# A change to a kernel

A Trainium2 kernel in raw Bass. Each change is traced through the code before it is run; then its result is given, and at the end why.

## The inputs

From the reference program:

~~~python
kernel_name = 'mk_cond_resid_d4_seqx_r4_e3e60c'
~~~

The reference program's inputs, by name, type and shape:

~~~text
x: float32 [8, 256, 1024]
itok_B_0_4: int32 [8]
condB_codebook: float32 [8]
itok_B_0_2: int32 [8]
itok_B_0_7: int32 [8]
L0_cond_weight: float32 [1024, 1024]
L0_cond_lora_A: float32 [5, 1024, 32]
L0_cond_lora_B_w: float32 [1024, 32]
L1_cond_weight: float32 [1024, 1024]
L1_cond_scale_log: float32 [1024, 8, 1]
L1_cond_lora_A: float32 [64, 1024]
L1_cond_lora_B: float32 [1024, 64]
L2_cond_W: float32 [1024, 1024]
L2_cond_lora_A: float32 [5, 1024, 32]
L2_cond_lora_B_w: float32 [1024, 32]
L3_cond_W: float32 [1024, 1024]
L3_cond_Wr: float32 [8, 1024]
L3_cond_A: float32 [8, 16, 1024]
L3_cond_B: float32 [8, 1024, 16]
~~~

## The kernel

This version passes the check below. Parts that the changes do not touch are left out, as marked.

~~~python
from contextlib import ExitStack
from math import factorial
import concourse.bass as bass
from concourse import mybir
ALU = mybir.AluOpType
ACT = mybir.ActivationFunctionType
AX = mybir.AxisListType
F32 = mybir.dt.float32
F32R = mybir.dt.float32r
I32 = mybir.dt.int32
U32 = mybir.dt.uint32
P = 128
LOG2E = 1.4426950408889634
LN2_HIGH = 0.693359375
LN2_LOW = -2.12194440054690583e-4
ROUND = 1.5 * (1 << 23)
EXP_TERMS = 8
EXP_LOW, EXP_HIGH = -87.0, 88.0
BANK = 512
class Chain:
    def __init__(self, eng, sem):
        self.eng, self.sem, self.n = eng, sem, 0
    def __call__(self, instruction):
        instruction.then_inc(self.sem, 1)
        self.n = self.n + 1
        self.eng.wait_ge(self.sem, self.n)
def build(nc, x, lab0, codebook, lab2, lab7, W0, A0, B0, W1, scale_log, A1, B1, W2, A2, B2, W3, Wr, A3, B3, out):
    BATCH, SEQ, D = x.shape
    LABELS, _, R = A0.shape
    R1 = A1.shape[0]
    E, RE, _ = A3.shape
    ER = E * RE
    KT = D // P
    G1 = scale_log.shape[1]
    LEVELS = codebook.shape[0]
    TILES = BATCH * SEQ // P
    PER_BATCH = SEQ // P
    C_H, C_LOGIT, C_LOW2 = D, D + ER, D + ER + E
    C_ALL = C_LOW2 + LABELS * R
    NR = ER + E
    assert (D, PER_BATCH, D // G1, ER, KT, LEVELS, R1, R) == (1024, 2, P, P, 8, 8, 64, 32)
    C_A = D + R
    PASSES = 3 * KT + 2
    B2_PASS, U_PASS = KT - 1, 3 * KT + 1
    HALF = KT // 2
    OFF = 2 * R
    SEL = (0, OFF + C_LOW2)
    W_TILE = C_LOW2 + 2 * R
    PART = W_TILE // 3
    Q = 32
    QUARTERS = P // Q
    SEL_PITCH = OFF + C_LOW2 + 2 * R
    def thirds(width):
        part = -(-width // 6) * 2
        return [(n * part, min(width, (n + 1) * part)) for n in range(3)]
    def pass_of(t):
        return t if t < B2_PASS else t + 1
    def splits(t):
        return t + 1 if t <= 2 * KT else t + 2
    with ExitStack() as ctx:
        def sb(name, shape, dt=F32):
            return ctx.enter_context(nc.sbuf_tensor(name, shape, dt))
        def sem(name):
            return ctx.enter_context(nc.semaphore(name))
        ident = sb("ident", [P, P])
        bp = sb("bp", [2 * R, C_ALL])
        bs = sb("bs", [P, KT, 2 * R], F32R)
        scale, rscale = sb("scale", [P, KT, G1]), sb("rscale", [P, KT, G1])
        exp_t, exp_n = sb("exp_t", [P, 2, KT, G1]), sb("exp_n", [P, KT, G1], I32)
        book = sb("book", [P, LEVELS])
        steps = sb("steps", [P, LEVELS])
        thr = sb("thr", [P, LEVELS])
        tmp8 = sb("tmp8", [P, 2 * LEVELS])
        labi = sb("labi", [1, 2 * BATCH], I32)
        labf = sb("labf", [1, 4 * BATCH])
        labu = sb("labu", [1, 2 * BATCH], I32)
        lab7i = sb("lab7i", [P, BATCH], I32)
        lab7f = sb("lab7f", [P, BATCH])
        iota_i = sb("iota_i", [P, E], I32)
        iota_f = sb("iota_f", [P, E])
        bias7 = sb("bias7", [P, BATCH, E])
        def place(name, at, shape, dt=F32):
            with ExitStack() as spot:
                if at:
                    spot.enter_context(nc.sbuf_tensor(f"{name}_at", [P, at // 4], F32))
                return spot.enter_context(nc.sbuf_tensor(name, shape, dt))
        T_LO = 42240
        hg_hi, hg_lo = place("hg_hi", 0, [P, KT, C_LOW2], F32R), place("hg_lo", T_LO, [P, KT, C_LOW2], F32R)
        w0_raw = place("w0_raw", T_LO, [P, KT, C_LOW2])
        hc_hi, hc_lo = place("hc_hi", 0, [P, KT, C_ALL], F32R), place("hc_lo", T_LO, [P, KT, C_ALL], F32R)
        h_hi, h_lo = place("h_hi", 0, [P, KT, SEL_PITCH], F32R), place("h_lo", T_LO, [P, KT, SEL_PITCH], F32R)
        q = place("q", 37120, [P, KT, P])
        ldelta = [place("ldelta0", T_LO + 37120, [P, D]), place("ldelta1", 196608, [P, D])]
        g = place("g", 84480, [P, KT, C_LOW2])
        cres = place("cres", 84480, [P, KT, C_ALL])
        a_hi, a_lo = place("a_hi", 121600, [P, D], F32R), place("a_lo", 125696, [P, D], F32R)
        bst = place("bst", 129792, [P, D], F32R)
        qtmp = place("qtmp", 133888, [P, KT, P])
        w_hi, w_lo = place("w_hi", 137984, [P, 2, KT, P], F32R), place("w_lo", 146176, [P, 2, KT, P], F32R)
        w_st = place("w_st", 154368, [P, 2, KT, P])
        a2_raw = place("a2_raw", 154368, [P, KT, LABELS * R])
        a_t = place("a_t", 162816, [P, KT, C_A])
        a0_raw = place("a0_raw", 154368, [P, KT, LABELS * R])
        low_hi = place("low_hi", 154368, [P, KT, LABELS * R], F32R)
        tsel_h, tsel_l = place("tsel_h", 159488, [P, 2, P], F32R), place("tsel_l", 160512, [P, 2, P], F32R)
        a0_hi = place("a0_hi", 126720, [P, KT, LABELS * R], F32R)
        a0_lo = place("a0_lo", 131840, [P, KT, LABELS * R], F32R)
        low_lo = place("low_lo", 162816, [P, KT, LABELS * R], F32R)
        x_st = place("x_st", 167936, [P, 2, D])
        xt = place("xt", 176128, [P, KT, P])[:]
        xt_hi, xt_lo = place("xt_hi", 180224, [P, 2, KT, P], F32R), place("xt_lo", 188416, [P, 2, KT, P], F32R)
        b3_raw = place("b3_raw", 196608, [P, KT, E, RE])
        b3_hi, b3_lo = place("b3_hi", 137984, [P, D], F32R), place("b3_lo", 146176, [P, D], F32R)
        vb_hi, vb_lo = place("vb_hi", 92672, [P, C_LOW2], F32R), place("vb_lo", 97312, [P, C_LOW2], F32R)
# ... lines 115 to 121 left out
        top_i = place("top_i", 114880, [P, 8], U32)
        def row(n, rows=slice(0, P), width=D):
            return a_t[rows, n, 0:width]
        a3_st, wr_st, b1_st, b2_st, a1_st = row(6), row(7, slice(0, E)), row(5), row(4, width=KT * R), row(3)
        b1_dup = b1_st.rearrange("p (k u r) -> p k u r", k=KT, u=2)
        b2_raw = b2_st.rearrange("p (k r) -> p k r", k=KT)
        acc = ctx.enter_context(nc.psum_tensor("acc", [P, 2, 3 * BANK], F32))
        aux = ctx.enter_context(nc.psum_tensor("aux", [P, 2 * BANK], F32))
        def in_banks(slot, h, c0, c1):
            lead = (OFF, 0)[h]
            for bank in range(3):
                a, b = max(c0, bank * PART - lead), min(c1, (bank + 1) * PART - lead)
                if a < b:
                    at = bank * BANK + a + lead - bank * PART
                    yield acc[:, slot, at:at + b - a], a, b
        def in_bank(slot, h, c0, c1):
            (where, _, _), = in_banks(slot, h, c0, c1)
            return where
        def v_columns(slot):
            return acc[:, slot, 0:2 * R] if slot == 0 else in_bank(slot, 1, C_LOW2, W_TILE)
        w3_in = [sem(f"w3_in{k}") for k in range(KT)]
        small_in, tables_in, a3_in, a2_in = sem("small_in"), sem("tables_in"), sem("a3_in"), sem("a2_in")
# ... lines 144 to 163 left out
        w_split = sem("w_split")
# ... lines 165 to 170 left out
        ld_ready = sem("ld_ready")
        ld_eye = sem("ld_eye")
        v_ready = sem("v_ready")
        n_ready = sem("n_ready")
        w1e_done = sem("w1e_done")
# ... lines 176 to 182 left out
        zeroed, eyed = sem("zeroed"), sem("eyed")
# ... lines 184 to 197 left out
        GLINKS = 10
        WARM, BRIDGE = 14, 16
        SELS = 4
        x_rows = x.rearrange("b s d -> (b s) d")
        out_rows = out.rearrange("b s d -> (b s) d")
        def slices(w):
            return w.rearrange("(k p) i -> p k i", p=P)
        WRITTEN = (tuple(range(KT)), tuple(range(KT)), tuple(reversed(range(KT))), tuple(range(KT)))
        def table_count(stage, k):
            return KT * stage + WRITTEN[stage].index(k) + 1
        def read_order(p):
            if p == 2 * KT:
                return tuple(reversed(range(KT)))
            if p == 2 * KT + 1:
                return tuple(reversed(range(KT - 1))) + (KT - 1,)
            return tuple(range(KT))
        def wait_used(eng, p, k):
            at = read_order(p).index(k)
            if at < KT - 1:
                eng.wait_ge(h_used, (KT - 1) * p + at + 1)
            else:
                eng.wait_ge(acc_done, p + 1)
        def a_block(m, ks=slice(0, KT)):
            return a_t[:, ks, 0:D].rearrange("p k (a f) -> p k a f", a=QUARTERS)[:, :, :, bass.ds(m * Q, Q)]
        def quartered(w):
            return w.rearrange("p k (a q) -> p k a q", a=QUARTERS)
        def tile_schedule(eng, tile):
            tile(0, 0, 0, False, True)
            tile(1, 0, 1, True, True)
            with eng.Fori(1, BATCH - 1) as b:
                for h in range(2):
                    tile(b * 2 + h, b, h, True, True)
            tile(TILES - 2, BATCH - 1, 0, True, True)
            tile(TILES - 1, BATCH - 1, 1, True, False)
            tile(TILES, BATCH, 0, True, None)
        a3_tiles = [(k, min(KT, k + 3)) for k in range(0, KT, 3)]
        def w3_at(k):
            return acc[:, 1, 0:D] if k % 2 else aux[:, :]
        def a3_at(bank, k0, k1):
            return acc[:, min(bank, 1), 2 * BANK:2 * BANK + (k1 - k0) * NR].rearrange("p (k c) -> p k c", k=k1 - k0)
        block = ctx.enter_context(nc.Block())
        @block.sync
        def _(sp):
            for h in range(2):
                sp.sem_inc(out_done[h], 32)
            def load_w2(t):
                if t >= 2:
                    sp.wait_ge(w_split, splits(t - 2))
                sp.dma_start(w_st[:, t % 2], slices(W2)[:, :, t * P:(t + 1) * P]).then_inc(w_in[t % 2], 16)
            def load_w1(n):
                sp.dma_start(row(n), W1[n * P:(n + 1) * P, :]).then_inc(w1_in[n], 16)
            for k in range(KT):
                sp.dma_start(g[:, :, k * P:(k + 1) * P], slices(W3)[:, :, k * P:(k + 1) * P]).then_inc(w3_in[k], 16)
# ... lines 251 to 257 left out
            for u in range(2):
                sp.dma_start(b1_dup[:, :, u], B1.rearrange("(k p) r -> p k r", p=P)).then_inc(lora_in, 16)
                sp.dma_start(row(3, slice(u * R1, (u + 1) * R1)), A1).then_inc(lora_in, 16)
            load_w1(0)
            load_w1(1)
# ... lines 263 to 281 left out
            load_w1(7)
            sp.wait_ge(w_split, splits(KT - 1))
            for l in range(LABELS):
                sp.dma_start(a2_raw[:, :, l * R:(l + 1) * R], A2[l].rearrange("(k p) r -> p k r", p=P)).then_inc(a2_in, 16)
            for k in range(KT):
                wait_used(sp, KT, k)
                sp.dma_start(w0_raw[:, k, 0:D], W0[k * P:(k + 1) * P, :]).then_inc(w0_in[k], 16)
                sp.dma_start(w0_raw[:, k, D:C_A], B0[k * P:(k + 1) * P, :]).then_inc(w0_in[k], 16)
            sp.wait_ge(w1e_done, KT)
            for e in range(E):
                sp.dma_start(b3_raw[:, :, e], B3[e].rearrange("(k p) r -> p k r", p=P)).then_inc(b3_in, 16)
            sp.wait_ge(a2_done, KT)
            for l in range(LABELS):
                for a in range(QUARTERS):
                    sp.dma_start(a0_raw[a * Q:(a + 1) * Q, :, l * R:(l + 1) * R],
                                 A0[l].rearrange("(a k q) r -> a q k r", a=QUARTERS, q=Q)[a]).then_inc(a0_in, 16)
            sp.wait_ge(w_split, splits(3 * KT - 1))
            sp.wait_ge(u_done, 1)
            def load_x(h, row):
                for a in range(QUARTERS):
                    f0 = a * (D // QUARTERS)
                    sp.dma_start(x_st[a * Q:(a + 1) * Q, h].rearrange("r (c f) -> r c f", c=QUARTERS),
                                 x_rows[bass.ds(row, P), f0:f0 + D // QUARTERS].rearrange("(c r) f -> r c f", r=Q)
                                 ).then_inc(x_in[h], 16)
            for t in range(2):
                load_x(t, t * P)
            BANK_2 = [list(in_banks(h, h, 0, D))[2][1] for h in range(2)]
            def tile_io(t, h, load, store):
                if load:
                    sp.wait_ge(x_tr, t * 2 + 2)
                    load_x(h, t * P + 2 * P)
                if store:
                    for bank in range(2):
                        sp.wait_ge(o_act[bank], t + 1)
                    c = BANK_2[h]
                    sp.dma_start(out_rows[bass.ds(t * P, P), 0:c], out_sb[:, h, 0:c]).then_inc(out_done[h], 16)
                    sp.wait_ge(o_dve, t + 1)
                    sp.dma_start(out_rows[bass.ds(t * P, P), c:D], out_sb[:, h, c:D]).then_inc(out_done[h], 16)
# ... lines 320 to 326 left out
            for t in range(TILES - 4, TILES):
                tile_io(t, t % 2, False, True)
            for h in range(2):
                sp.wait_ge(out_done[h], 32 * (TILES // 2 + 1))
        @block.gpsimd
        def _(pool):
            def add_eye(tile, m):
                return pool.tensor_tensor(tile[:, m, :], tile[:, m, :], ident[:], ALU.add)
            pool.memset(ident[:], 0.0).then_inc(made, 1)
            pool.wait_ge(made, 1)
            pool.affine_select(out=ident[:], in_=ident[:], compare_op=ALU.not_equal, fill=1.0, base=0,
                               pattern=[[-1, P]], channel_multiplier=1).then_inc(made, 1)
            pool.iota(iota_i[:], pattern=[[1, E]], base=0, channel_multiplier=0).then_inc(made, 1)
            pool.wait_ge(made, 3)
            pool.memset(a_lo[R1:2 * R1].bitcast(F32), 0.0).then_inc(a1_zero, 1)
            pool.wait_ge(a1_zero, 1)
            def eye_w2(t):
                pool.wait_ge(w_in[t % 2], 16 * (t // 2 + 1))
                add_eye(w_st[:, t % 2], t).then_inc(w_eye, 1)
            def eye_delta(n):
                pool.wait_ge(v_ready, n + 1)
                at = ldelta[n % 2][:, n * P:(n + 1) * P]
                pool.tensor_tensor(at, at, ident[:], ALU.add).then_inc(ld_eye, 1)
            def eye_w0(k):
                pool.wait_ge(w0_in[k], 32)
                at = w0_raw[:, k, k * P:(k + 1) * P]
                pool.tensor_tensor(at, at, ident[:], ALU.add).then_inc(w0_eye, 1)
            for k in range(KT):
                pool.wait_ge(w3_in[k], 16)
                add_eye(g[:, :, k * P:(k + 1) * P], k).then_inc(w3_eye, 1)
                if k == 0:
                    eye_w2(0)
            eye_w2(1)
            for n in range(4):
                eye_w2(n + 2)
                eye_delta(n)
            eye_w2(6)
            eye_w2(7)
            eye_delta(4)
            for k in range(KT):
                eye_w0(k)
            for n in (5, 6, 7):
                eye_delta(n)
            def label(which, b):
                return pool.value_load(labu[0:1, bass.ds(b + which * BATCH, 1)], min_val=0, max_val=LABELS - 1)
            def select(h, c, label_, parts):
                for dst, src in zip((h_hi, h_lo), parts):
                    pool.tensor_copy(dst[:, :, SEL[h] + c:SEL[h] + c + R],
                                     src[:, :, bass.ds(label_ * R, R)]).then_inc(sel_ready, 1)
            def select_both(h, l0, l2):
                select(h, 0, l0, (a0_hi, a0_lo))
                select(h, R, l2, (low_hi, low_lo))
            def twice(ap, rows):
                return ap.unsqueeze(1).to_broadcast([rows, 2, ap.shape[-1]])
            def mixer(l2, h):
                for ts, c, rows in ((tsel_h, c_hi, P), (tsel_l, c_lo, 2 * R)):
                    pool.tensor_copy(ts[0:rows, h].rearrange("p (u c) -> p u c", u=2)[:, :, R:2 * R],
                                     twice(c[0:rows, bass.ds(l2 * R, R)], rows)).then_inc(tsel_ready, 1)
            pool.wait_ge(w_split, splits(KT - 1))
            for n, ts in enumerate((tsel_h, tsel_l)):
                pool.memset(ts[:].bitcast(F32), 0.0).then_inc(zeroed, 1)
            pool.wait_ge(zeroed, 2)
            for n, (h, rows) in enumerate(((0, slice(0, 2 * R)), (1, slice(0, 2 * R)), (0, slice(2 * R, P)),
                                           (1, slice(2 * R, P)))):
                pool.tensor_copy(tsel_h[rows, h].rearrange("p (u c) -> p u c", u=2),
                                 twice(ident[rows, rows], 2 * R)).then_inc(eyed, 1)
                pool.wait_ge(eyed, n + 1)
            pool.wait_ge(tables, 2)
            first_l0, first_l2 = label(0, 0), label(1, 0)
            pool.wait_ge(a0_done, 1)
            pool.wait_ge(acc_done, PASSES)
            select(0, 0, first_l0, (a0_hi, a0_lo))
            pool.wait_ge(low_done, 1)
            select(0, R, first_l2, (low_hi, low_lo))
            pool.wait_ge(h_ready, 4 * KT)
            select_both(1, first_l0, first_l2)
            pool.wait_ge(vb_done, 5)
            for h in range(2):
                mixer(first_l2, h)
            with pool.Fori(1, BATCH) as b:
# ... lines 407 to 415 left out
        def _(act):
            act.sem_inc(acc_free, 2)
            def w_high(t, src, dst=None):
                dst = w_hi[:, t % 2] if dst is None else dst
                act.copy(dst, src).then_inc(w_hi_done, 1)
            def w2_high(t):
                act.wait_ge(w_eye, t + 1)
                w_high(t, w_st[:, t % 2])
            for k in range(KT):
                act.wait_ge(w3_t, k + 1)
                act.copy(hg_hi[:, k, 0:D], w3_at(k)).then_inc(split_hi, 1)
                if k == 0:
                    w2_high(0)
                if k in (0, 1):
                    act.wait_ge(a3_t, k + 1)
                    for bank in ((0, 1), (2,))[k]:
                        k0, k1 = a3_tiles[bank]
                        act.copy(hg_hi[:, k0:k1, C_H:C_LOW2], a3_at(bank, k0, k1)).then_inc(a3_hd, 1)
            w2_high(1)
            act.wait_ge(lora_in, 64)
            act.copy(a_hi[:], a1_st).then_inc(a1_hd, 1)
            act.wait_ge(b1_t, 1)
            act.mul(bst[:], aux[:, :], 0.5).then_inc(b1_hd, 1)
            act.wait_ge(small_in, 64)
            act.mul(bs[:, :, 0:R], b2_raw, 0.5).then_inc(b2_hd, 1)
            def copy_delta(n):
                act.wait_ge(ld_done, n + 1)
                if n >= 2:
                    act.wait_ge(w1e_done, n - 1)
                act.copy(ldelta[n % 2][:], aux[:, :]).then_inc(ld_ready, 1)
            def normalise(n):
                act.wait_ge(v_ready, n + 1)
                act.wait_ge(tables, 1)
                for gr in range(G1):
                    at = a_t[:, n, gr * P:(gr + 1) * P]
                    act.activation(at, at, ACT.Copy, scale=rscale[:, n, gr:gr + 1]).then_inc(n_ready, 1)
            def evacuate(dst, slot, row0, rows, width):
                parts = thirds(width)
                part = parts[0][1]
                banks = acc[row0:row0 + rows, slot, :].rearrange("p (n c) -> p n c", n=3)
                even = 3 if width == 3 * part else 2
                last = act.copy(dst[:, 0:even * part].rearrange("p (n c) -> p n c", n=even), banks[:, 0:even, 0:part])
                if even == 2:
                    last.then_inc(acc_part, 1)
                    last = act.copy(dst[:, 2 * part:width], banks[:, 2, 0:width - 2 * part])
                last.then_inc(acc_free, 1)
            def w2_step(t):
                act.wait_ge(acc_done, pass_of(t - 2) + 1)
                w2_high(t)
            def w1_high(n):
                act.wait_ge(w1_t, n + 1)
                act.wait_ge(acc_done, pass_of(KT + n - 2) + 1)
                w_high(n, aux[:, :].rearrange("p (k o) -> p k o", k=KT))
            def out_g(m):
                p = pass_of(m)
                act.wait_ge(acc_done, p + 1)
                evacuate(g[:, m, :], p % 2, 0, P, C_LOW2)
            def out_a(n):
                p = pass_of(KT + n)
                act.wait_ge(acc_done, p + 1)
                evacuate(a_t[:, n, :], p % 2, 0, P, C_A)
            def w0_high(k):
                act.wait_ge(w0_eye, k + 1)
                wait_used(act, KT, k)
                act.copy(hg_hi[:, k, 0:C_A], w0_raw[:, k, 0:C_A]).then_inc(split_hi, 1)
            copy_delta(0)
            w2_step(2)
            out_g(0)
            normalise(0)
            copy_delta(1)
            w2_step(3)
            out_g(1)
            normalise(1)
            copy_delta(2)
            w2_step(4)
            out_g(2)
            w2_step(5)
            out_g(3)
            normalise(2)
            copy_delta(3)
            w2_step(6)
            out_g(4)
            normalise(3)
            copy_delta(4)
            w2_step(7)
            out_g(5)
            out_g(6)
            normalise(4)
            copy_delta(5)
            act.wait_ge(acc_done, B2_PASS + 1)
            evacuate(bp[R:2 * R, :], B2_PASS % 2, 0, R, C_LOW2)
            w1_high(0)
            for k in range(6):
                w0_high(k)
            out_g(7)
            for k in range(6, KT):
                w0_high(k)
            w1_high(1)
            normalise(5)
            copy_delta(6)
            out_a(0)
            w1_high(2)
            out_a(1)
            w1_high(3)
            normalise(6)
            copy_delta(7)
            out_a(2)
            w1_high(4)
            out_a(3)
            normalise(7)
            w1_high(5)
            out_a(4)
            w1_high(6)
            out_a(5)
            w1_high(7)
            out_a(6)
            def a_high(t):
                act.wait_ge(acc_done, t)
                w_high(t, a_block(t - 2 * KT), quartered(w_hi[:, t % 2]))
            act.wait_ge(acc_done, 2 * KT)
            act.wait_ge(acc_free, 2 + 2 * KT)
            w_high(0, a_block(0, slice(0, KT - 1)), quartered(w_hi[:, 0, 0:KT - 1]))
            act.wait_ge(acc_part, KT + 1)
            act.wait_ge(a2_in, 16 * LABELS)
            act.wait_ge(w1e_done, KT)
            for k in WRITTEN[2]:
                wait_used(act, 2 * KT, k)
                act.copy(hc_hi[:, k, 0:C_LOW2], g[:, k, :]).then_inc(split_hi, 1)
                act.copy(hc_hi[:, k, C_LOW2:], a2_raw[:, k, :]).then_inc(a2_hd, 1)
            out_a(7)
            act.wait_ge(acc_free, 2 + 2 * KT + 1)
            w_high(0, a_block(0, slice(KT - 1, KT)), quartered(w_hi[:, 0, KT - 1:KT]))
            act.mul(bs[:, :, 0:R], a_t[:, :, D:C_A], 0.5).then_inc(u_hd, 1)
            a_high(2 * KT + 1)
            def out_c(m, slot):
                evacuate(cres[:, m, :], slot, 0, P, C_ALL)
            with act.Fori(0, KT // 2 - 1) as i:
                for h in range(2):
# ... lines 554 to 557 left out
            act.wait_ge(a0_in, 16 * LABELS * QUARTERS)
            act.copy(a0_hi[:], a0_raw[:]).then_inc(a0_hd, 1)
            act.wait_ge(acc_done, 3 * KT)
            out_c(6, 1)
            act.wait_ge(b3_t, 1)
            act.copy(b3_hi[:], aux[:, :]).then_inc(b3_hd, 1)
            def x_high(t, h, half):
                act.wait_ge(x_tr, t * 2 + (half + 1))
                ks = slice(half * HALF, (half + 1) * HALF)
                act.copy(xt_hi[:, h, ks, :], xt[:, ks, :]).then_inc(x_hd, 1)
            x_high(0, 0, 0)
            x_high(0, 0, 1)
            act.wait_ge(acc_done, 3 * KT + 1)
            out_c(7, 0)
            act.wait_ge(acc_free, 2 + 3 * KT + 1)
            act.copy(low_hi[:], cres[:, :, C_LOW2:]).then_inc(low_hd, 1)
            for k in WRITTEN[3]:
                wait_used(act, U_PASS, k)
                act.copy(h_hi[:, k, OFF:OFF + C_LOW2], cres[:, k, 0:C_LOW2]).then_inc(split_hi, 1)
            act.wait_ge(acc_done, PASSES)
            evacuate(bp[0:R, :], 1, R, R, C_ALL)
            def split_bp():
                act.wait_ge(bp_added, 2)
                act.wait_ge(h_ready, 4 * KT)
                for half in range(2):
                    act.copy(c_hi[half * 2 * R:half * 2 * R + R, :], bp[0:R, C_LOW2:C_ALL]).then_inc(vb_hd, 1)
                for half in range(2):
                    act.copy(vb_hi[half * 2 * R:(half + 1) * 2 * R, :], bp[:, 0:C_LOW2]).then_inc(vb_hd, 1)
            def tile(t, b, h, finish, ahead):
                if finish:
                    act.wait_ge(v_tr, t)
                    act.copy(vt[:], aux[:, BANK:BANK + P]).then_inc(v_hd, 1)
                if ahead:
                    if finish:
                        act.wait_ge(main_done, t)
                    x_high(t + 1, 1 - h, 0)
                if finish:
                    act.wait_ge(mix_done, t)
                    act.copy(vm[:], aux[:, BANK + P:BANK + 2 * P]).then_inc(m_hd, 1)
                    act.wait_ge(d_ready, t)
                    act.activation(gate[:, 24:25], gate[:, 25:26], ACT.Exp).then_inc(e_ready, 1)
# ... lines 599 to 602 left out
                if finish:
                    act.wait_ge(g_tr, t)
                    act.copy(hgt_h[:], aux[:, BANK + 2 * P:BANK + 3 * P]).then_inc(g_hd, 1)
                    act.wait_ge(out_done[1 - h], (b + h) * 32)
                    for bank, (where, c0, c1) in enumerate(list(in_banks(1 - h, 1 - h, 0, D))[:2]):
                        act.wait_ge(o_done, t * 3 + (bank - 2))
                        act.copy(out_sb[:, 1 - h, c0:c1], where).then_inc(o_act[bank], 1)
            tile_schedule(act, tile)
        @block.vector
        def _(dve):
            link = Chain(dve, dve_chain)
            def w_low(t, src, count, dst=None, high=None):
                dst, high = (w_lo[:, t % 2], w_hi[:, t % 2]) if dst is None else (dst, high)
                dve.wait_ge(w_hi_done, count)
                dve.tensor_tensor(dst, src, high.bitcast(F32), ALU.subtract).then_inc(w_split, 1)
            def w2_low(t):
                w_low(t, w_st[:, t % 2], t + 1)
# ... lines 620 to 643 left out
            link(dve.tensor_scalar(book[:], book[:], tmp8[:, 10:11], None, ALU.mult))
            link(dve.tensor_tensor(thr[:, 0:7], book[:, 0:7], book[:, 1:8], ALU.add))
            link(dve.tensor_scalar(thr[:, 0:7], thr[:, 0:7], 0.5, None, ALU.mult))
            link(dve.tensor_tensor(steps[:, 0:7], book[:, 1:8], book[:, 0:7], ALU.subtract))
            def th(j):
                return thr[:, j:j + 1]
            link(dve.tensor_tensor(th(1), th(1), th(3), ALU.min))
            link(dve.tensor_tensor(th(5), th(5), th(3), ALU.max))
            link(dve.tensor_tensor(th(0), th(0), th(1), ALU.min))
            link(dve.tensor_tensor(th(6), th(6), th(5), ALU.max))
            link(dve.tensor_scalar(th(2), th(2), th(1), th(3), ALU.max, ALU.min))
            link(dve.tensor_scalar(th(4), th(4), th(3), th(5), ALU.max, ALU.min))
            xs, n_f, r_, p_ = scale[:], rscale[:], exp_t[:, 0], exp_t[:, 1]
            link(dve.tensor_scalar(xs, xs, EXP_LOW, EXP_HIGH, ALU.max, ALU.min))
            link(dve.tensor_scalar(n_f, xs, LOG2E, ROUND, ALU.mult, ALU.add))
            link(dve.tensor_scalar(n_f, n_f, ROUND, None, ALU.subtract))
            link(dve.scalar_tensor_tensor(out=r_, in0=n_f, scalar=-LN2_HIGH, in1=xs, op0=ALU.mult, op1=ALU.add))
            link(dve.scalar_tensor_tensor(out=r_, in0=n_f, scalar=-LN2_LOW, in1=r_, op0=ALU.mult, op1=ALU.add))
            link(dve.tensor_scalar(p_, r_, 1.0 / factorial(EXP_TERMS), None, ALU.mult))
            for d in range(EXP_TERMS - 1, 0, -1):
                link(dve.scalar_tensor_tensor(out=p_, in0=p_, scalar=1.0 / factorial(d), in1=r_,
                                              op0=ALU.add, op1=ALU.mult))
            link(dve.tensor_scalar(p_, p_, 1.0, None, ALU.add))
            link(dve.tensor_scalar(n_f, n_f, 127.0, float(1 << 23), ALU.add, ALU.mult))
            link(dve.tensor_copy(exp_n[:], n_f))
            link(dve.tensor_tensor(xs, p_, exp_n[:].bitcast(F32), ALU.mult))
            dve.reciprocal(rscale[:], xs).then_inc(tables, 1)
            def labels():
# ... lines 672 to 674 left out
                link(dve.tensor_scalar(labf[:, nb:], labf[:, 0:nb], 0.0, float(LABELS), ALU.is_lt, ALU.mult))
                link(dve.tensor_tensor(labf[:, 0:nb], labf[:, 0:nb], labf[:, nb:], ALU.add))
                link(dve.tensor_scalar(labf[:, 0:nb], labf[:, 0:nb], 0.0, LABELS - 1.0, ALU.max, ALU.min))
                dve.tensor_copy(labu[:], labf[:, 0:nb]).then_inc(tables, 1)
                dve.wait_ge(made, 3)
                link(dve.tensor_copy(iota_f[:], iota_i[:]))
                link(dve.tensor_copy(lab7f[:], lab7i[:]))
                for b in range(BATCH):
                    last = dve.tensor_scalar(bias7[:, b, :], iota_f[:], lab7f[:, b:b + 1], 5.0, ALU.is_equal, ALU.mult)
                link(last)
            def split_b2():
                dve.wait_ge(b2_hd, 1)
                dve.scalar_tensor_tensor(out=bs[:, :, R:], in0=b2_raw, scalar=0.5, in1=bs[:, :, 0:R].bitcast(F32),
                                         op0=ALU.mult, op1=ALU.subtract).then_inc(b2_done, 1)
            def quantise(x, part, steps_=None):
                n = a_t[:, x, 0:D].rearrange("p (k i) -> p k i", k=KT)
                if part == 0:
                    dve.wait_ge(n_ready, G1 * (x + 1))
                    link(dve.tensor_scalar(q[:], n, th(0), steps[:, 0:1], ALU.is_gt, ALU.mult))
                for j in steps_ or ((1, 2), (3, 4), (5, 6))[part]:
                    link(dve.tensor_scalar(qtmp[:], n, th(j), steps[:, j:j + 1], ALU.is_gt, ALU.mult))
                    link(dve.tensor_tensor(q[:], q[:], qtmp[:], ALU.add))
                if part == 2:
                    link(dve.scalar_tensor_tensor(out=n, in0=q[:], scalar=book[:, 0:1],
                                                  in1=scale[:, x, :].unsqueeze(2).to_broadcast([P, KT, P]),
                                                  op0=ALU.add, op1=ALU.mult))
                    dve.wait_ge(ld_eye, x + 1)
                    dve.tensor_tensor(row(x), row(x), ldelta[x % 2][:], ALU.add).then_inc(w1e_done, 1)
            def add_delta(x):
                dve.wait_ge(w1_in[x], 16)
                dve.wait_ge(ld_ready, x + 1)
                dve.tensor_tensor(row(x), row(x), ldelta[x % 2][:], ALU.add).then_inc(v_ready, 1)
            def add_bp(rows, slot, psum_rows, width):
                for bank, (c0, c1) in enumerate(thirds(width)):
                    last = dve.tensor_tensor(bp[rows, c0:c1], acc[psum_rows, slot, bank * BANK:bank * BANK + c1 - c0],
                                             bp[rows, c0:c1], ALU.add)
                    if bank < 2:
                        last.then_inc(bp_part, 1)
                last.then_inc(bp_added, 1)
            def w1_low(n):
                w_low(n, aux[:, :].rearrange("p (k o) -> p k o", k=KT), KT + n + 1)
            def w0_low(k):
                dve.wait_ge(split_hi, KT + k + 1)
                dve.tensor_tensor(hg_lo[:, k, 0:C_A], w0_raw[:, k, 0:C_A], hg_hi[:, k, 0:C_A].bitcast(F32),
                                  ALU.subtract).then_inc(h_ready, 1)
            w2_low(2)
            add_delta(0)
            split_b2()
            quantise(0, 0)
            quantise(0, 1)
            w2_low(3)
            add_delta(1)
            quantise(0, 2)
# ... lines 728 to 745 left out
            dve.wait_ge(acc_part, B2_PASS + 1)
            add_bp(slice(R, 2 * R), B2_PASS % 2, slice(R, 2 * R), C_LOW2)
            w1_low(0)
            w0_low(0)
# ... lines 750 to 776 left out
            def a_low(ks, count):
                w_low(0, a_block(0, ks), count, quartered(w_lo[:, 0, ks]), quartered(w_hi[:, 0, ks]))
# ... lines 779 to 798 left out
            dve.wait_ge(b3_hd, 1)
            dve.tensor_tensor(b3_lo[:], aux[:, :], b3_hi[:].bitcast(F32), ALU.subtract).then_inc(b3_done, 1)
            def x_turn(t, h, half, load):
                dve.wait_ge(x_in[h], 16 * QUARTERS * load)
                if not isinstance(t, int) or t:
                    dve.wait_ge(x_hd, t * 2 + (half - 1))
                    dve.wait_ge(x_split, t * 2 + (half - 1))
                dve.sem_inc(x_seen, 1)
                ks = slice(half * HALF, (half + 1) * HALF)
                dve.transpose(xt.rearrange("p k (c r) -> p c k r", r=Q)[:, :, ks].bitcast(U32),
                              x_st[:, h].rearrange("p (c k q) -> p c k q", c=QUARTERS, q=Q)[:, :, ks].bitcast(U32)
                              ).then_inc(x_tr, 1)
            def x_low(t, h, half):
                dve.wait_ge(x_hd, t * 2 + (half + 1))
                ks = slice(half * HALF, (half + 1) * HALF)
                dve.tensor_tensor(xt_lo[:, h, ks, :], xt[:, ks, :],
                                  xt_hi[:, h, ks, :].bitcast(F32), ALU.subtract).then_inc(x_split, 1)
# ... lines 816 to 833 left out
            def split_bp():
                dve.wait_ge(vb_hd, 2)
                dve.tensor_tensor(c_lo[0:R], bp[0:R, C_LOW2:C_ALL], c_hi[0:R].bitcast(F32), ALU.subtract).then_inc(vb_done, 1)
                dve.wait_ge(vb_hd, 3)
                dve.tensor_tensor(vb_lo[0:2 * R], bp[:, 0:C_LOW2], vb_hi[0:2 * R].bitcast(F32),
                                  ALU.subtract).then_inc(vb_done, 1)
            def tile(t, b, h, finish, ahead):
# ... lines 841 to 882 left out
                if finish:
# ... lines 884 to 888 left out
                    where, c0, c1 = list(in_banks(s, s, 0, D))[2]
                    dve.tensor_copy(out_sb[:, s, c0:c1], where).then_inc(o_dve, 1)
            base = link.n
            tile_schedule(dve, tile)
        @block.tensor
        def _(pe):
            def turn_tile(dst, src):
                return pe.transpose(dst, src, ident[0:src.shape[0], 0:src.shape[0]])
            TABLES = ((hg_hi, hg_lo), (hg_hi, hg_lo), (hc_hi, hc_lo))
            WIDTHS = (C_LOW2, C_A, C_ALL)
            def tile_of(stage, k, at, slot, pairs, banks=(0, 1, 2)):
                pe.wait_ge(h_ready, table_count(stage, k))
                if stage == 2:
                    pe.wait_ge(a2_done, WRITTEN[2].index(k) + 1)
                for n, (a, b) in enumerate(pairs):
                    for bank in banks:
                        c0, c1 = thirds(WIDTHS[stage])[bank]
                        last = pe.matmul(acc[0:a.shape[-1], slot, bank * BANK:bank * BANK + c1 - c0],
                                         a[:, k, :], b[:, k, c0:c1], start=(at == 0 and n == 0),
                                         stop=(at == KT - 1 and n == len(pairs) - 1), skip_group_check=True)
                if 2 in banks:
                    last.then_inc(h_used if at < KT - 1 else acc_done, 1)
            def three_pairs(stage, h):
                hi, lo = TABLES[stage]
                return (w_hi[:, h], hi), (w_hi[:, h], lo), (w_lo[:, h], hi)
            def small_pass(stage, p):
                hi, lo = TABLES[stage]
                for at, k in enumerate(read_order(p)):
                    tile_of(stage, k, at, p % 2, ((bs, hi), (bs[:, :, 0:R], lo)))
            def turn_w3(k):
                pe.wait_ge(w3_eye, k + 1)
                if k >= 2:
                    pe.wait_ge(h_ready, k - 1)
                for n in range(KT):
                    last = turn_tile(w3_at(k)[:, n * P:(n + 1) * P], g[:, n, k * P:(k + 1) * P])
                last.then_inc(w3_t, 1)
            pe.wait_ge(made, 2)
            for _ in range(WARM):
                turn_tile(acc[:, 0, 2 * BANK:2 * BANK + P], ident[:])
            turn_w3(0)
            def turn_a3(tiles):
                for c0, c1, st in ((0, ER, a3_st), (ER, NR, wr_st)):
                    for bank in tiles:
                        k0, k1 = a3_tiles[bank]
                        for k in range(k0, k1):
                            last = turn_tile(a3_at(bank, k0, k1)[:, k - k0, c0:c1], st[:, k * P:(k + 1) * P])
                last.then_inc(a3_t, 1)
            for _ in range(BRIDGE):
                turn_tile(acc[:, 0, 2 * BANK:2 * BANK + P], ident[:])
            pe.wait_ge(a3_in, 32)
            turn_a3((0, 1))
            pe.wait_ge(w_split, 1)
            tile_of(0, 0, 0, 0, three_pairs(0, 0), (0, 1))
            for k in range(KT):
# ... lines 943 to 951 left out
                if k == KT - 1:
                    pe.wait_ge(lora_in, 64)
                    pe.wait_ge(h_ready, KT - 1)
                    for n in range(KT):
                        last = turn_tile(aux[:, n * P:(n + 1) * P], b1_dup[:, n].rearrange("p u r -> p (u r)"))
                    last.then_inc(b1_t, 1)
                tile_of(0, k, k, 0, three_pairs(0, 0), (0, 1, 2) if k else (2,))
            def delta(n):
                if n == 0:
                    pe.wait_ge(b1_done, 1)
                    pe.wait_ge(a1_zero, 1)
                    pe.wait_ge(a1_done, 1)
                elif n < 6:
                    pe.wait_ge(ld_ready, n)
                else:
                    pe.wait_ge(w_split, splits(KT + 2 * n - 11))
                for a, first in ((a_hi, True), (a_lo, False)):
                    for bank in range(2):
                        cols = slice(bank * BANK, (bank + 1) * BANK)
                        last = pe.matmul(aux[:, cols], bst[:, n * P:(n + 1) * P], a[:, cols], start=first, stop=not first,
                                         skip_group_check=True)
                last.then_inc(ld_done, 1)
            def turn_w1(n):
                pe.wait_ge(w1e_done, n + 1)
                if n in (0, 2, 4):
                    pe.wait_ge(ld_ready, 6 + n // 2)
                else:
                    pe.wait_ge(w_split, splits(KT + n - 1))
                for k in range(KT):
                    last = turn_tile(aux[:, k * P:(k + 1) * P], a_t[:, n, k * P:(k + 1) * P])
                last.then_inc(w1_t, 1)
            DELTA_FIRST = {3: 2, 4: 3, 5: 4, 7: 5}
            DELTA_AT = {(1, 1): 0, (1, 6): 1, (9, 6): 6, (11, 6): 7}
            TURN_W1_AT = 3
            def one_pass(stage, p, t):
                pe.wait_ge(w_split, splits(t))
                pe.wait_ge(acc_free, p + 1)
                for at, k in enumerate(read_order(p)):
                    if (p, at) in DELTA_AT:
                        delta(DELTA_AT[p, at])
                    if at == TURN_W1_AT and KT <= p < 2 * KT:
                        turn_w1(p - KT)
                    if at == KT - 1 and p == 2 * KT + 1:
                        pe.wait_ge(w_split, splits(t) + 1)
                    tile_of(stage, k, at, p % 2, three_pairs(stage, t % 2))
            for p in range(1, 2 * KT + 1):
                if p in DELTA_FIRST:
                    delta(DELTA_FIRST[p])
                if p == B2_PASS:
                    pe.wait_ge(b2_done, 1)
                    pe.wait_ge(acc_free, p + 1)
                    small_pass(0, p)
                    continue
                if p == B2_PASS + 2:
                    pe.wait_ge(bp_added, 1)
                one_pass(0 if p <= KT else 1, p, p if p < B2_PASS else p - 1)
            one_pass(2, 2 * KT + 1, 2 * KT)
            with pe.Fori(0, KT // 2 - 1) as i:
                for h in range(2):
                    m = i * 2 + h
                    pe.wait_ge(w_split, m + 2 * KT + 3)
                    pe.wait_ge(acc_free, m + 2 * KT + 3)
                    for k in range(KT):
                        tile_of(2, k, k, h, three_pairs(2, (h + 1) % 2))
            pe.wait_ge(b3_in, 16 * E)
            pe.wait_ge(w_split, splits(2 * KT - 1))
            for k in range(KT):
                last = turn_tile(aux[:, k * P:(k + 1) * P], b3_raw[:, k].rearrange("p e r -> p (e r)"))
            last.then_inc(b3_t, 1)
            one_pass(2, 3 * KT, 3 * KT - 1)
# ... lines 1022 to 1024 left out
            def three(dst, a, b, start=False, stop=False):
                (ah, al), (bh, bl) = a, b
                for n, (p, q) in enumerate(((ah, bh), (ah, bl), (al, bh))):
                    last = pe.matmul(dst, p, q, start=start and n == 0, stop=stop and n == 2, skip_group_check=True)
                return last
            def tile(t, b, h, finish, ahead):
                s = 1 - h
                def products(k, slot, banks):
                    for n, (a, b) in enumerate(((xt_hi, h_hi), (xt_hi, h_lo), (xt_lo, h_hi))):
                        for bank in banks:
                            c0 = (0, OFF)[slot] + bank * PART
                            last = pe.matmul(acc[:, slot, bank * BANK:bank * BANK + PART],
                                             a[:, slot, k, :], b[:, k, c0:c0 + PART],
                                             start=(k == 0 and n == 0), stop=False, skip_group_check=True)
                    return last
                if ahead is not None:
                    pe.wait_ge(x_split, t * 2 + 2)
                    if finish:
                        if isinstance(t, int) and t == 1:
                            pe.wait_ge(bp_added, 2)
                            pe.wait_ge(b3_done, 1)
# ... lines 1046 to 1055 left out
                for k in range(KT):
# ... lines 1057 to 1062 left out
                    if finish and k == 0:
                        pe.wait_ge(v_out, t)
                        turn_tile(aux[:, BANK:BANK + P], v_sb[:].rearrange("p u c -> p (u c)")).then_inc(v_tr, 1)
                    if finish and k == 2:
                        pe.wait_ge(v_split, t)
# ... lines 1068 to 1096 left out
_INS = ['x', 'itok_B_0_4', 'condB_codebook', 'itok_B_0_2', 'itok_B_0_7', 'L0_cond_weight', 'L0_cond_lora_A',
        'L0_cond_lora_B_w', 'L1_cond_weight', 'L1_cond_scale_log', 'L1_cond_lora_A', 'L1_cond_lora_B',
        'L2_cond_W', 'L2_cond_lora_A', 'L2_cond_lora_B_w', 'L3_cond_W', 'L3_cond_Wr', 'L3_cond_A', 'L3_cond_B']
def kernel(**inputs):
# ... lines 1101 to 1106 left out
    for name in _INS:
        a = _np.ascontiguousarray(inputs[name])
        arrays[f"in_{name}_dram"] = a
        args.append(nc.dram_tensor(f"in_{name}_dram", a.shape, _mybir.dt.from_np(a.dtype), kind="ExternalInput").ap())
    shape = inputs['x'].shape
    args.append(nc.dram_tensor("out_0_dram", shape, _mybir.dt.float32, kind="ExternalOutput").ap())
# ... lines 1113 to 1116 left out
~~~

## The check

Each version is built for the chip and then run in the instruction-level simulator with its race detector on. The run must end, and the outputs must be finite and agree with the reference within bounds. A version can fail by a data race, a semaphore race, a deadlock, NaN or inf, wrong values, a read of memory that it has not written, or a refusal by the build. The simulator fills memory that was never written with NaN and refuses most reads of bytes that still belong to an earlier tile.

## Change 1, to the kernel above

~~~diff
--- before.py
+++ after.py
@@ -51,7 +51,7 @@
     QUARTERS = P // Q
     SEL_PITCH = OFF + C_LOW2 + 2 * R
     def thirds(width):
-        part = -(-width // 6) * 2
+        part = min(-(-width // 6) * 2, BANK) if width < C_ALL else BANK
         return [(n * part, min(width, (n + 1) * part)) for n in range(3)]
     def pass_of(t):
         return t if t < B2_PASS else t + 1
@@ -90,7 +90,12 @@
         hc_hi, hc_lo = place("hc_hi", 0, [P, KT, C_ALL], F32R), place("hc_lo", T_LO, [P, KT, C_ALL], F32R)
         h_hi, h_lo = place("h_hi", 0, [P, KT, SEL_PITCH], F32R), place("h_lo", T_LO, [P, KT, SEL_PITCH], F32R)
         q = place("q", 37120, [P, KT, P])
-        ldelta = [place("ldelta0", T_LO + 37120, [P, D]), place("ldelta1", 196608, [P, D])]
+        ldelta0, ldelta1 = place("ldelta0", T_LO + 37120, [P, D]), place("ldelta1", 196608, [P, D])
+        ldelta2 = [place("ldelta2_a", 159488, [P, 6 * P]), place("ldelta2_b", 83456, [P, 2 * P])]
+        def ldelta(n):
+            if n == 6:
+                return [(ldelta2[0][:], slice(0, 6 * P)), (ldelta2[1][:], slice(6 * P, D))]
+            return [((ldelta0, ldelta1)[n % 2][:], slice(0, D))]
         g = place("g", 84480, [P, KT, C_LOW2])
         cres = place("cres", 84480, [P, KT, C_ALL])
         a_hi, a_lo = place("a_hi", 121600, [P, D], F32R), place("a_lo", 125696, [P, D], F32R)
@@ -345,7 +350,8 @@
                 add_eye(w_st[:, t % 2], t).then_inc(w_eye, 1)
             def eye_delta(n):
                 pool.wait_ge(v_ready, n + 1)
-                at = ldelta[n % 2][:, n * P:(n + 1) * P]
+                c0 = n * P
+                at = next(piece[:, c0 - c.start:c0 - c.start + P] for piece, c in ldelta(n) if c.start <= c0 < c.stop)
                 pool.tensor_tensor(at, at, ident[:], ALU.add).then_inc(ld_eye, 1)
             def eye_w0(k):
                 pool.wait_ge(w0_in[k], 32)
@@ -440,9 +446,11 @@
             act.mul(bs[:, :, 0:R], b2_raw, 0.5).then_inc(b2_hd, 1)
             def copy_delta(n):
                 act.wait_ge(ld_done, n + 1)
-                if n >= 2:
+                if n >= 2 and n != 6:
                     act.wait_ge(w1e_done, n - 1)
-                act.copy(ldelta[n % 2][:], aux[:, :]).then_inc(ld_ready, 1)
+                for piece, c in ldelta(n):
+                    last = act.copy(piece, aux[:, c])
+                last.then_inc(ld_ready, 1)
             def normalise(n):
                 act.wait_ge(v_ready, n + 1)
                 act.wait_ge(tables, 1)
@@ -511,15 +519,15 @@
             for k in range(6, KT):
                 w0_high(k)
             w1_high(1)
+            copy_delta(6)
             normalise(5)
-            copy_delta(6)
             out_a(0)
             w1_high(2)
             out_a(1)
             w1_high(3)
             normalise(6)
+            out_a(2)
             copy_delta(7)
-            out_a(2)
             w1_high(4)
             out_a(3)
             normalise(7)
@@ -699,11 +707,15 @@
                                                   in1=scale[:, x, :].unsqueeze(2).to_broadcast([P, KT, P]),
                                                   op0=ALU.add, op1=ALU.mult))
                     dve.wait_ge(ld_eye, x + 1)
-                    dve.tensor_tensor(row(x), row(x), ldelta[x % 2][:], ALU.add).then_inc(w1e_done, 1)
+                    plus_delta(x).then_inc(w1e_done, 1)
+            def plus_delta(x):
+                for piece, c in ldelta(x):
+                    last = dve.tensor_tensor(a_t[:, x, c], a_t[:, x, c], piece, ALU.add)
+                return last
             def add_delta(x):
                 dve.wait_ge(w1_in[x], 16)
                 dve.wait_ge(ld_ready, x + 1)
-                dve.tensor_tensor(row(x), row(x), ldelta[x % 2][:], ALU.add).then_inc(v_ready, 1)
+                plus_delta(x).then_inc(v_ready, 1)
             def add_bp(rows, slot, psum_rows, width):
                 for bank, (c0, c1) in enumerate(thirds(width)):
                     last = dve.tensor_tensor(bp[rows, c0:c1], acc[psum_rows, slot, bank * BANK:bank * BANK + c1 - c0],
@@ -981,7 +993,7 @@
                     last = turn_tile(aux[:, k * P:(k + 1) * P], a_t[:, n, k * P:(k + 1) * P])
                 last.then_inc(w1_t, 1)
             DELTA_FIRST = {3: 2, 4: 3, 5: 4, 7: 5}
-            DELTA_AT = {(1, 1): 0, (1, 6): 1, (9, 6): 6, (11, 6): 7}
+            DELTA_AT = {(1, 1): 0, (1, 6): 1, (10, 0): 6, (12, 0): 7}
             TURN_W1_AT = 3
             def one_pass(stage, p, t):
                 pe.wait_ge(w_split, splits(t))
~~~

### Trace

1. The diff, in order.
- `thirds`: new part width for width C_ALL; touches acc, bp, cres, `acc_part`.
- `ldelta` becomes a function; n=6 gets `ldelta2_a` at 159488 and `ldelta2_b` at 83456.
- `eye_delta`: picks the piece holding column n*128.
- `copy_delta`: no `w1e_done` wait for n=6; copies by piece.
- ACT order: `copy_delta(6)` before `normalise(5)`; `copy_delta(7)` after `out_a(2)`.
- DVE: `plus_delta` replaces two adds.
- PE: delta 6 at (10,0), delta 7 at (12,0).

2. Sizes. `g` at 84480 and `a_hi` at 121600 give 37120 = 32*C_LOW2, so C_LOW2 = 1160 and E = 8. T_LO = 42240 = 32*C_ALL gives C_ALL = 1320, so LABELS*R = 160. C_A = 1056.

3. `thirds`. 1160: 194*2 = 388, unchanged. 1056: 352, unchanged. 1320: formerly 440, now 512, giving (0,512), (512,1024), (1024,1320). A 512-column fp32 matmul fills one 2 KiB bank exactly, the limit the Trainium skill gives in its PSUM page. `evacuate` finds 1320 != 1536, so even = 2: it copies 1024 columns, then 296 from bank 2. Matmul and `add_bp` use the same `thirds`, so columns agree.

4. Does the extra `acc_part` increment upset a wait? Before, 1320 = 3*440 gave none. Stage 0 gives 8 `out_g` plus one bp evacuation = 9, and stage 1 has 1056 = 3*352, none. The printed waits are 8 and KT+1 = 9, both met by stage 0 alone on one in-order ACT queue. The new increments start with `out_c`, after both. Nothing printed waits for a later count.

5. Piece bytes. `ldelta2_a`: 159488 + 3072 = 162560, the end of `w_st`, before `a_t` at 162816. `ldelta2_b`: 83456 + 1024 = 84480, between the end of `ldelta0` (79360 + 4096 = 83456) and `g`. Slices 0:768 and 768:1024 cover all of D. For n=6, `eye_delta` has c0 = 768, which falls in piece b at offset 0. All operands are SBUF for Pool.

6. Is `w_st[:,1]` free when `copy_delta(6)` writes it? `w1_high(1)` precedes it and waits `w1_t` 2; `turn_w1(1)` waits `splits(8)` = 9 on `w_split`, above the 8 that ends `w2_low(7)`. The W2 load, Pool's eye and ACT's high copy of tile 7 lie before that split. `a2_raw` occupies 154368..159488 and stops where the piece begins. `w0_raw` ends at 79360, so it misses piece b. `hc_lo` covers piece b, but it belongs to stage 2, whose low halves are written by DVE; its unseen lines are not judged. The dropped `w1e_done` 5 wait guarded `ldelta0`, which n=6 no longer uses.

7. PE order. delta(6) at (10,0) waits `splits(9)` = 10, which is `w1_low(1)`, so both ACT's and DVE's reads of aux are over. `turn_w1(2)` at (10,3) waits `ld_ready` 7. delta(7) at (12,0) waits `splits(11)` = 12, `w1_low(3)`; `turn_w1(4)` at (12,3) waits `ld_ready` 8. aux is guarded.

8. Can the new order hang? `copy_delta(6)` needs `ld_done` 7, so pass 9 issued, `w_split` 10 and `acc_free` 11 (2 + passes 0..8, `out_g(7)` earlier in ACT). `out_a(2)` needs `acc_done` 12, i.e. pass 11, which comes before delta(7). Pass 12 needs `acc_free` 13, through `out_a(1)`. The ACT and PE side has no cycle. A hang would need DVE to put `quantise(5, 0)` ahead of `w1_low(1)` or of a stage-1 `w0_low`; the DVE lines there are left out, so this stays open.

9. Who else writes 159488..162560 while delta 6 lives? `tsel_h` is at 159488 and `tsel_l` at 160512, each 1024 bytes, so they cover 159488..161536: columns 0..511 of `ldelta2_a`. Pool runs `for n in (5, 6, 7): eye_delta(n)`, then `pool.wait_ge(w_split, splits(KT - 1))`, which is 8 and long met, then `pool.memset(ts[:].bitcast(F32), 0.0)` over both, then the identity copies into `tsel_h`.

10. What orders that memset after the last read of delta 6? That read is `plus_delta(6)` at the end of `quantise(6, 2)`, announced by `w1e_done` 7. Pool never waits on `w1e_done` in the printed lines. Its strongest gate is `v_ready` 8 in `eye_delta(7)`, posted by `add_delta(7)`. `add_delta(7)` needs `ld_ready` 8, and `copy_delta(7)` waits only for `w1e_done` 6, the end of row 5. So no cross-engine wait requires row 6 to be finished; only DVE program order could.

11. DVE order. The lines holding `add_delta(7)` and `quantise(6, 2)` are left out. The printed start reads `quantise(0, 1)`, `w2_low(3)`, `add_delta(1)`, `quantise(0, 2)`: the next row's delta is added before the current row's last part, so that ACT normalises ahead. The two-buffer scheme, with `copy_delta(n)` waiting for row n-2 only, serves the same purpose. If row 7 follows that arrangement, `v_ready` 8 fires before `quantise(6, 2)`, which still has four full-width steps, the scale step and the wait on `ld_eye` before reading piece a. Pool needs one small 128-column add before its memset. The memset then lands on columns 0..511 of delta 6 with nothing between it and the DVE read.

12. Before the change these bytes had no tenant after `w2_low(7)`, so the wait for `w_split` 8 covered the memset. The new tenant extends their life to `w1e_done` 7, and that wait does not cover it. If DVE instead finished row 6 before `add_delta(7)`, the `v_ready` chain would close it.

13. Weighing. Splitting columns, aux reuse and the `w_st` handover all close. The hang in step 8 depends on an order with no printed sign. The overlap of Pool's `tsel` memset with delta 6 has no explicit wait, and the printed DVE pattern points to the unsafe order. The race detector would report it before wrong values are compared. The forecast is a data race on SBUF, with doubt left by the missing DVE lines.

Verdict before the run: it fails with a data race (chance of passing: 36 in 100).

### Result

The version failed with a data race.

~~~text
RaceCondition: Single-core race (core 0)
READ(ldelta2_a) without proper synchronization with prior op WRITE(tsel_h) which is Pool instruction #42, but this READ is only synchronized with Pool instructions through #40.
Prior Instruction I-381 :  PL Memset wait:S[w_split]>=8 out=[dt.float32@tsel_h_set:[[256, 128], [1, 256]]] mode=Const constant=0  update:S[zeroed]++1
Current Instruction I-1440 : DVE TensorTensor wait:S[ld_eye]>=7 out=[dt.float32@a_t_set+6336:[[8448, 128], [1, 768]]] in=[dt.float32@a_t_set+6336:[[8448, 128], [1, 768]], dt.float32@ldelta2_a_set:[[768, 128], [1, 768]]] op=AluOpType.add 
~~~

## Trying a fix

Steps 9 to 11 found it: Pool #42, I-381, is the memset of `tsel_h` behind `w_split` 8, and I-1440 is `plus_delta(6)` reading `ldelta2_a` behind `ld_eye` 7. Pool must wait for `w1e_done` 7 before the memsets.

~~~diff
--- before.py
+++ after.py
@@ -390,4 +390,5 @@
                                      twice(c[0:rows, bass.ds(l2 * R, R)], rows)).then_inc(tsel_ready, 1)
             pool.wait_ge(w_split, splits(KT - 1))
+            pool.wait_ge(w1e_done, KT - 1)
             for n, ts in enumerate((tsel_h, tsel_l)):
                 pool.memset(ts[:].bitcast(F32), 0.0).then_inc(zeroed, 1)
~~~

`w1e_done` 7 follows both pieces of `plus_delta(6)`, so both memsets and the identity copies come after the read. Pool has already posted all eight `ld_eye` counts, so no cycle shows. The eighth increment follows the seven counted ones on DVE. The main risk is a second fault in stage 2, where the 512-column parts and new `acc_part` counts meet left-out lines. Chance of passing: 85 in 100.

The patched version passed the check.

The run confirms that the wait closes the race and that the order of waits ends with correct values in the simulator; the patched version was not run on a chip. The patch cures the fault and keeps the whole change, but gives up zeroing the `tsel` tiles while row 6 is unfinished. "Pool must wait for `w1e_done` 7" is too narrow: `w_split` 15 follows that count through `turn_w1(6)`. No other printed place needs mending.

## Why change 1 failed

The rule is that a write which reuses bytes must be ordered after the last access of every earlier tenant, here a read. It comes from the message and, for engines that run in parallel without a semaphore, from the Trainium skill's architecture page. Before the change, of the printed tiles only the upper part of `w_st` had to be dead at these bytes, and the old wait followed `w2_low(7)`. A chip's result could be wrong too: zeros or identity values could replace part of delta 6 before it is added (not run).

The trace in hindsight. The forecast before the change was run was right. Steps 9 and 10 decided it. Step 11 inferred the DVE order from row 0, the relevant lines being left out; the message shows that the memset did come before the read.

Step 10 is false in "`copy_delta(7)` waits only for `w1e_done` 6": it also waits for `ld_done` 8, reached after `w_split` 12. Neither requires row 6 to be finished, so the finding stands.

Step 8 names too few orders that would hang. With delta 6 moved to (10, 0), all of pass 9 is issued first and its last tiles need `w0_low(6)` and `w0_low(7)`, so `add_delta(6)` ahead of either on DVE would hang as well.

Step 8's hang rested on left-out lines. The patched version keeps that ACT and PE order and ends, which settles it in the simulator. Its pass also supports steps 3 to 7.

To carry over. When a change places a new buffer over bytes freed earlier, list every later tile at those addresses and check that the next writer is ordered after the new buffer's last access, not only after the old tenant's.
